# A change to a kernel

A Trainium2 kernel in raw Bass. Each change is traced through the code before it is run; then its result is given, and at the end why.

## The inputs

From the reference program:

~~~python
kernel_name = 'mk_cond_resid_d4_seqx_r8_958dd9'
~~~

The reference program's inputs, by name, type and shape:

~~~text
x: float32 [128, 32, 256]
itok_B_1_198: int32 [128]
itok_Bx257_0_4111: int32 [128, 257]
itok_B_37_3939: int32 [128]
itok_B_0_6: int32 [128]
itok_B_0_7: int32 [128]
fside_8xS_0: float32 [8, 32]
L0_cond_weights: float32 [200, 32, 32]
L1_cond_Wq: float32 [256, 256]
L1_cond_Wk: float32 [128, 256]
L1_cond_Wv: float32 [128, 256]
L1_cond_Wo: float32 [256, 256]
L1_cond_q_norm_scale: float32 [32]
L1_cond_k_norm_scale: float32 [32]
L1_cond_k_blocks: float32 [4112, 4, 16, 32]
L1_cond_v_blocks: float32 [4112, 4, 16, 32]
L2_cond_W: float32 [256, 256]
L2_cond_A: float32 [8, 16, 256]
L2_cond_Bm: float32 [8, 256, 16]
L2_cond_scalings: float32 [8]
L3_cond_weights: float32 [8, 32, 32]
~~~

## The kernel

This version passes the check below. Parts that the changes do not touch are left out, as marked.

~~~python
import numpy as np
import concourse.bass as bass
from concourse import mybir
from contextlib import ExitStack
F32 = mybir.dt.float32
I32 = mybir.dt.int32
ALU = mybir.AluOpType
ACT = mybir.ActivationFunctionType
AX = mybir.AxisListType
P = 128
B, T, D = 128, 32, 256
ROWS = B * T
BPT = P // T
TILES = ROWS // P
G, GSZ, HD = 4, 2, 32
# ... lines 16 to 18 left out
BLK = 16
# ... lines 20 to 27 left out
WS = 3
NW = B * WS
RS = 11
RSP = 12
KEYS = RS * BLK
KC = KEYS // 2
PH = 4
# ... lines 35 to 40 left out
RANK = 16
NAD = P // RANK
# ... lines 43 to 56 left out
def build(nc, a):
    ctx = ExitStack()
    with ctx:
        def sb(name, shape, dt=F32):
            return ctx.enter_context(nc.sbuf_tensor(name, shape, dt))
        def sem(name):
            return ctx.enter_context(nc.semaphore(name))
# ... lines 64 to 73 left out
        writer_keys = dram("writer_keys", [NW])
        block_rows = dram("block_rows", [NW * BLK, 2 * KV])
        block_rows_by_b = block_rows.rearrange("(b j o) e -> j b (o e)", j=WS, o=BLK)
# ... lines 77 to 81 left out
        k_slots = dram("k_slots", [2, B * RSP], I32)
        v_slots = dram("v_slots", [2, B * G * RSP], I32)
        ident = sb("ident", [P, P])
# ... lines 85 to 89 left out
        head_scale = sb("head_scale", [P, G])
# ... lines 91 to 103 left out
        slot_idx = sb("slot_idx", [P, PH, 2 * 3 + 2 * RSP], I32)
        slot_now = sb("slot_now", [P, 2 * 3 + 2 * RSP], I32)
# ... lines 106 to 108 left out
        w_idx = sb("w_idx", [P, WS], I32)
        idx_cols = sb("idx_cols", [P, 4], I32)
        arena = sb("arena", [P, 25600])
        rows_all = arena[:, 0:12288].rearrange("p (j e) -> p j e", j=WS)
        rows_kv = arena[:, 0:12288].rearrange("p (j o n e) -> p j n o e", j=WS, o=BLK, n=2)
        blk_k = arena[:, 12288:18432].rearrange("p (j e) -> p j e", j=WS)
        blk_v = arena[:, 18432:24576].rearrange("p (j e) -> p j e", j=WS)
        k_raw = arena[:, 0:6144].rearrange("p (u g o d) -> p u g o d", u=3, g=G, o=BLK)
        v_raw = arena[:, 6144:11776]
# ... lines 118 to 132 stand in the diff
        hot_w = small[:, 544:544 + NBLK]
        iota_row = small[:, 816:816 + NBLK]
        wkey_bc = small[:, 1088:1088 + NW]
        order_bc = small[:, 1472:1472 + NW]
        scrap = small[:, 1856:1856 + NW]
        m_bc = small[:, 2240:2240 + B]
        tmp_bc = small[:, 2368:2368 + B]
        read_blk = small[:, 2496:2496 + RSP]
        read_w = small[:, 2512:2512 + RSP]
        wblk = small[:, 2528:2528 + WS]
        wkey = small[:, 2532:2532 + WS]
        own_w = small[:, 2540:2540 + WS]
        limits = small[:, 2544:2553].rearrange("p (n j) -> p n j", j=WS)
# ... lines 146 to 157 left out
        same_key = small[:, 2880:2880 + NW]
        later_key = small[:, 544:544 + NW]
        table_i = sb("table_i", [P, NBLK], I32)
        kv_bc_i = sb("kv_bc_i", [P, 2, B], I32)
        r_int = sb("r_int", [P, 2 * RSP + 2 * G * RSP], I32)
# ... lines 163 to 166 left out
        PAIRS = TILES // 2
# ... lines 168 to 177 left out
        qt = [cut(at, 512).rearrange("p (h r) -> p h r", h=GSZ) for at in (6656, 7168, 1024, 4096)]
# ... lines 179 to 201 left out
        q_bd = [q_area[:, 1024 * s:1024 * s + 1024].rearrange("p (b g n) -> p b g n", b=BPT, g=G) for s in range(2)]
        oT_ph = small[:, 0:GSZ * PROWS].rearrange("p (h r) -> p h r", h=GSZ)
        low = small[:, GSZ * PROWS:GSZ * PROWS + 512]
        bank = [ctx.enter_context(nc.psum_tensor(f"bank{i}", [P, 512], F32)) for i in range(8)]
        names = """weights_in qkv_in const_in table_in kv_in idx_in w0_gath w3_gath w0_eye w3_eye w0_out w3_out w0_in w3_in b3_in
            w0_clear w3_clear row_const tab_const pool_const ident_ready pool_step held wtr_done wtr_moved w_eye dve_pre
            angles_ready act_pre dve_tab keys_out keys_back xt_in0 xt_in1 xt_in2 xt_in3 l0_done x1_ready x1_out0 x1_out1
# ... lines 209 to 215 stand in the diff
            o_moved y_done y_moved lo_done lo_moved x3_done x3_moved l3_done l3_moved out_done0 out_done1""".split()
        S = {n: sem(n) for n in names}
        block = ctx.enter_context(nc.Block())
        def rounds(do, last):
            for r in range(last):
                do(r, r % 4, lambda lo, hi=99: lo <= r < hi)
# ... lines 222 to 228 left out
        wtr = []
        for c in range(2):
            for oc in range(2):
                wtr.append((wq_n[:, oc, c * P:c * P + P],
                            wqkv[:, c, 0:D].rearrange("p (h g d) -> p g h d", h=GSZ, g=G)[:, 2 * oc:2 * oc + 2], True))
            wtr.append((wk_n[:, c * P:c * P + P], wqkv[:, c, D:D + KV], False))
            wtr.append((wv_n[:, c * P:c * P + P], wqkv[:, c, D + KV:D + 2 * KV], False))
        for oc in range(2):
            for h in range(GSZ):
                wtr.append((wo_p[:, oc, h, :],
                            woT[:, h, oc * P:oc * P + P], False))
            for c in range(2):
                wtr.append((w_n[:, oc, c * P:c * P + P], wT[:, c, oc * P:oc * P + P], False))
            wtr.append((a_n[:, oc * P:oc * P + P], aT[:, oc, :], False))
# ... lines 243 to 249 stand in the diff
                             (kv_col[:, 0:1], a["itok_B_37_3939"].rearrange("(b o) -> b o", o=1))):
                sp.dma_start(dst, src).then_inc(S["table_in"], 16)
            lens = a["itok_B_37_3939"].rearrange("(o b) -> o b", o=1)
            sp.dma_start(kv_bc_i[:, 0, :], lens.broadcast_to([P, B])).then_inc(S["kv_in"], 16)
# ... lines 254 to 259 stand in the diff
                        sp.wait_ge(S["l0_done"], r - 3)
                    sp.dma_start(xt[s4], x_rows[PAIR * r:PAIR * r + PAIR, :].rearrange("(i p) d -> p i d", p=P)
                                 ).then_inc(S[f"xt_in{s4}"], 16)
                if on(3, PAIRS + 3):
                    here = r - 3
# ... lines 265 to 271 stand in the diff
                                     (bm_n[:, 0], a["L2_cond_Bm"].rearrange("n (c p) r -> c p n r", p=P)[0]),
                                     (bm_n[:, 1], a["L2_cond_Bm"].rearrange("n (c p) r -> c p n r", p=P)[1])):
                        sp.dma_start(dst, src).then_inc(S["weights_in"], 16)
            rounds(a1, PAIRS + 3)
            for s in range(2):
                sp.wait_ge(S[f"x1_out{s}"], 16 * (PAIRS // 2))
            def a2(r, s4, on):
                if on(0, PAIRS):
                    if on(4):
                        sp.wait_ge(S["q_done"], r - 3)
                    elif on(2):
                        sp.wait_ge(S["kv_done"], PAIRS)
                    sp.dma_start(x1q[s4], x1_T.rearrange("c p r -> p c r")[:, :, PAIR * r:PAIR * r + PAIR]
                                 ).then_inc(S[f"x1_in{s4}"], 16)
# ... lines 286 to 297 stand in the diff
                for j in range(BPT):
                    sp.dma_start(w3_bd[T * j:T * j + T, :, T * j:T * j + T],
                                 w3_by_b.rearrange("(i j) (t d) -> j t i d", j=BPT, d=T)[j][:, bass.ds(ph * 8, 8), :]
                                 ).then_inc(S["w3_in"], 16)
            def store(ph, i):
                sp.wait_ge(S["l3_moved"], 8 * ph + i + 1)
                sp.dma_start(out_rows[bass.ds(ph * PROWS + i * P, P), :], o_t[i % 2]).then_inc(S[f"out_done{i % 2}"], 16)
            def load_q(ph, half):
                sp.dma_start(qT_ph[:, :, half * UROWS:(half + 1) * UROWS],
                             q_T.rearrange("h p r -> p h r")[:, :, bass.ds(ph * PROWS + half * UROWS, UROWS)]).then_inc(S[f"q_in{half}"], 16)
            def load_x1(ph, half):
                sp.dma_start(xT_ph[:, :, half * UROWS:(half + 1) * UROWS],
                             x1_T.rearrange("c p r -> p c r")[:, :, bass.ds(ph * PROWS + half * UROWS, UROWS)]
                             ).then_inc(S[f"x1_unit{half}"], 16)
            def phase(ph, later, more):
                if later:
                    sp.wait_ge(S["x3_done"], 8 * ph - 4)
                load_x1(ph, 0)
                if later:
                    for i in range(4, 8):
                        store(ph - 1, i)
                    sp.wait_ge(S["x3_done"], 8 * ph)
                load_x1(ph, 1)
                if later:
                    sp.wait_ge(S["l3_done"], 8 * ph)
                else:
                    sp.wait_ge(S["w3_clear"], 1)
                load_w3(ph)
                if more:
                    sp.wait_ge(S["qbd_ready"], 8 * ph + 4)
# ... lines 328 to 330 left out
                if more:
                    sp.wait_ge(S["qbd_ready"], 8 * ph + 8)
# ... lines 333 to 339 left out
            for s in range(2):
                sp.wait_ge(S[f"out_done{s}"], 16 * PH * 4)
        @block.gpsimd
        def _(pool):
# ... lines 344 to 362 left out
            link(g.memset(ident[:, :], 0.0))
            link(g.affine_select(out=ident[:, :], in_=ident[:, :], compare_op=ALU.not_equal, fill=1.0, base=0,
                                 pattern=[[-1, P]], channel_multiplier=1))
            g.engine_nop().then_inc(S["ident_ready"], 1)
            g.iota(order_bc, pattern=[[1, WS], [WS, B]], base=1, channel_multiplier=0,
                   allow_small_or_imprecise_dtypes=True).then_inc(S["row_const"], 1)
            g.iota(own_w, pattern=[[1, WS]], base=1, channel_multiplier=WS,
                   allow_small_or_imprecise_dtypes=True).then_inc(S["row_const"], 1)
# ... lines 371 to 377 stand in the diff
            g.indirect_dma_start(gathered[:, 1, :], None, a["L3_cond_weights"].rearrange("s c d -> s (c d)"),
                                 bass.IndirectOffsetOnAxis(ap=idx_cols[:, 1:2], axis=0),
                                 bounds_check=7, oob_is_err=False).then_inc(S["w3_gath"], 16)
# ... lines 381 to 393 stand in the diff
                                ).then_inc(S["w_eye"], 1)
                for h in range(GSZ):
                    g.tensor_copy(wo_p[:, oc, h, :].rearrange("p (g d) -> p g d", g=G),
                                  wo_n[:, oc, :].rearrange("p (g h d) -> p g h d", g=G, h=GSZ)[:, :, h, :]).then_inc(S["w_eye"], 1)
            pool.wait_ge(S["w3_gath"], 32)
            for j in range(BPT):
                m = mask_wide[T * j:T * j + T, :]
                link(g.memset(m, 0.0))
                link(g.affine_select(out=m, in_=m, compare_op=ALU.is_ge, fill=NEG, base=OFFS,
                                     pattern=[[-1, KEYS + OFFS]], channel_multiplier=1))
                link(g.affine_select(out=m, in_=m, compare_op=ALU.is_ge, fill=NEG, base=WINDOW - 1 - OFFS,
                                     pattern=[[1, KEYS + OFFS]], channel_multiplier=-1))
            pool.wait_ge(S["idx_ready"], BPT)
            pool.wait_ge(S["base_out"], 16 * WS)
            for r in range(PAIRS):
                pool.wait_ge(S["rows_ready"], r + 1)
                pool.wait_ge(S["v_copied"], r + 1)
                for i in range(2):
                    g.indirect_dma_start(block_rows, bass.IndirectOffsetOnAxis(ap=row_idx[:, 2 * r + i:2 * r + i + 1], axis=0),
                                         kv_o[r][:, i, :], None, bounds_check=NW * BLK - 1, oob_is_err=False
                                         ).then_inc(S["rows_out"], 16)
                if r == 0:
                    link(g.memset(head_scale[:, :], SCALE))
                    link(g.affine_select(out=head_scale[:, :], in_=head_scale[:, :], compare_op=ALU.is_ge, fill=0.0, base=0,
                                         pattern=[[-T, BPT]], channel_multiplier=1))
                    link(g.affine_select(out=head_scale[:, :], in_=head_scale[:, :], compare_op=ALU.is_ge, fill=0.0, base=T - 1,
# ... lines 420 to 428 stand in the diff
                              rows_kv[:, j, 1, :, :].rearrange("p o (g d) -> p g o d", g=G)).then_inc(S["v_spread"], 1)
                pool.wait_ge(S["v_spread"], j + 1)
                pool.dma_start(merged_v.rearrange("(b j) e -> j b e", j=WS)[j], blk_v[:, j, :]).then_inc(S["merged_v_out"], 16)
            pool.wait_ge(S["slots_back"], 64)
            pool.wait_ge(S["k_spread"], WS)
            def gather(n, i):
                done = ("orig_in", "merged_in")[n]
                if i < 3:
                    g.indirect_dma_start(k_raw[:, i].rearrange("p g o d -> p (g o d)"), None, (k_by_block, merged_k)[n],
                                         bass.IndirectOffsetOnAxis(ap=slot_now[:, 3 * n + i:3 * n + i + 1], axis=0),
                                         bounds_check=(CACHE, NW)[n] - 1, oob_is_err=False).then_inc(S[done], 16)
                else:
                    r = i - 3
                    c = 6 + RSP * n + r
                    g.indirect_dma_start(v_raw[:, ROW_G * r:ROW_G * (r + 1)], None, (v_by_head, merged_v_by_head)[n],
                                         bass.IndirectOffsetOnAxis(ap=slot_now[:, c:c + 1], axis=0),
                                         bounds_check=(CACHE, NW)[n] * G - 1, oob_is_err=False).then_inc(S[done], 16)
            NG = 3 + RS
            g.tensor_copy(slot_now[:, :], slot_idx[:, 0, :]).then_inc(S["slots_now"], 1)
# ... lines 448 to 451 left out
            pool.wait_ge(S["merged_k_out"], 16 * WS)
            pool.wait_ge(S["merged_v_out"], 16 * WS)
            for i in range(NG):
                gather(1, i)
            pool.wait_ge(S["qtr_done"], PAIRS)
            def phase(ph, later, more):
                for b in range(PB + 1):
                    if b < PB:
# ... lines 460 to 464 left out
                        g.tensor_tensor(masks[b % 8], mask_wide[:, bass.ds(at, KEYS)],
                                        cols[:, 15:16].broadcast_to([P, KEYS]), op=ALU.add).then_inc(S["mask_ready"], 1)
# ... lines 467 to 487 left out
        def _(pe):
# ... lines 489 to 491 left out
            for n in range(NQKV):
                if n >= 4:
                    pe.wait_ge(S["wtr_moved"], n - 3)
                nc.tensor.transpose(bank[n % 4][:, 0:P], wtr[n][0], ident[:, :]).then_inc(S["wtr_done"], 1)
            pe.wait_ge(S["wtr_moved"], NQKV)
            pe.wait_ge(S["w0_in"], 16 * 2 * BPT)
            def a1(r, s4, on):
                s = s4 % 2
                if on(0, PAIRS):
                    if on(2):
                        pe.wait_ge(S["x1_ready"], r - 1)
                    pe.wait_ge(S[f"xt_in{s4}"], 16 + 4 * (r - s4))
                    for i in range(2):
                        for c in range(2):
                            last = mm(bank[s][:, c * PAIR + i * P:c * PAIR + i * P + P], xt[s4][:, i, c * P:c * P + P],
                                      w0_bd[r // 8][:, (2 * r + i) % 16, :], start=True, stop=True)
                    last.then_inc(S["l0_done"], 1)
                if on(1, PAIRS + 1):
                    pe.wait_ge(S["x1_ready"], r)
# ... lines 511 to 513 left out
                    for i in range(2):
                        for c in range(2):
                            last = mm(bank[2 + (r - 1) % 4][:, i * 256:i * 256 + 256], x1t[1 - s][:, c, i * P:i * P + P],
                                      wqkv[:, c, D:2 * D], start=c == 0, stop=c == 1)
                    last.then_inc(S["kv_done"], 1)
# ... lines 519 to 532 stand in the diff
                    pe.wait_ge(S[f"x1_in{s4}"], 16 + 4 * (r - s4))
                    if on(4):
                        pe.wait_ge(S["dve_q"], 5 * (r - 4) + 2)
                    else:
                        pe.wait_ge(S["dve_a"], 5 * (PAIRS - 4 + r) + 2)
                        pe.wait_ge(S["v_copied"], PAIRS - 3 + r)
                    for i in range(2):
                        for c in range(2):
                            last = mm(bank[2 + s4][:, i * 256:i * 256 + 256], x1q[s4][:, c, i * P:i * P + P],
                                      wqkv[:, c, 0:D], start=c == 0, stop=c == 1)
                    last.then_inc(S["q_done"], 1)
                if on(2, PAIRS + 2):
                    pe.wait_ge(S["q_ready"], r - 1)
# ... lines 546 to 552 stand in the diff
                                                       q_o[s][:, i, h * P:h * P + P], ident[:, :])
                    last.then_inc(S["qtr_done"], 1)
            rounds(a2, PAIRS + 2)
            def finish(w, piece, first):
# ... lines 557 to 559 left out
                if what == "y":
# ... lines 561 to 565 left out
                    for h in range(GSZ):
                        last = mm(bank[5 + q][:, :], woT[:, h, q * P:q * P + P], oT_ph[:, h, r0:r0 + UROWS],
                                  start=h == 0, stop=h == GSZ - 1)
                    last.then_inc(S["y_done"], 1)
                elif what == "lo":
                    pe.wait_ge(S["y_moved"], 2 * unit + 2)
                    for c in range(2):
                        last = mm(bank[5][:, :], aT[:, c, :], xT_ph[:, c, r0:r0 + UROWS], start=c == 0, stop=c == 1)
                    last.then_inc(S["lo_done"], 1)
                elif what == "x3":
# ... lines 576 to 581 left out
                    mm(bank[6][:, 0:D], low[:, q * P:q * P + P], bT[:, :], start=False, stop=True).then_inc(S["x3_done"], 1)
                else:
                    pe.wait_ge(S["x3_moved"], 4 * unit + q + 1)
                    pe.wait_ge(S["w3_in"], 16 * BPT * turn)
                    if q or not first:
                        pe.wait_ge(S["l3_moved"], 4 * unit + q)
                    mm(bank[7][:, 0:D], w3_bd[:, 4 * half + q, :], x3[q % 2], start=True, stop=True).then_inc(S["l3_done"], 1)
# ... lines 589 to 599 left out
            def phase(ph, later, more):
# ... lines 601 to 603 left out
                for step in range(STEPS):
                    b = step
                    if b < PB:
                        if b % BPT == 0:
                            pe.wait_ge(S["qbd_ready"], 8 * ph + b // BPT + 1)
# ... lines 609 to 666 left out
        def _(dve):
# ... lines 668 to 693 left out
            v.tensor_scalar(wkey[:, 2:3], wkey[:, 2:3], -1.0, None, ALU.add).then_inc(S["dve_tab"], 1)
# ... lines 695 to 720 left out
            dve.wait_ge(S["keys_back"], 16)
# ... lines 722 to 740 left out
            dve.wait_ge(S["key_step"], 4 * WS + 1)
# ... lines 742 to 773 left out
            def rotate_heads(heads, table, at, chain):
                v.tensor_tensor(by_head(rot_c, heads), by_head(nrm, heads),
                                table[:, 0, at, :][:, :, None, :].broadcast_to([P, 2, heads, HD]), op=ALU.mult).then_inc(S[chain], 1)
# ... lines 777 to 781 left out
            def a1(r, s4, on):
                s = s4 % 2
                if on(1, PAIRS + 1):
                    dve.wait_ge(S["sq_done"], r)
                    v.reduce_sum(ssum[1 - s][:, 0:2 * G], sq[1 - s][:, 0:2 * KV].rearrange("p (h d) -> p h d", d=HD), axis=AX.X
                                 ).then_inc(S["ms_done"], 1)
                if on(2, PAIRS + 2):
# ... lines 789 to 792 left out
                    v.reciprocal(rstd[s][:, 0:2 * G], rtmp[s][:, 0:2 * G]).then_inc(S["dve_a"], 1)
                if r == 2:
                    dve.wait_ge(S["idx_turned"], 1)
                    for j in range(BPT):
                        v.tensor_copy(row_idx[T * j:T * j + T, :], bank[7][0:T, j:B:BPT]).then_inc(S["idx_ready"], 1)
# ... lines 798 to 800 left out
                if on(2, PAIRS + 2):
                    dve.wait_ge(S["dve_a"], base + 1)
                    ps = bank[2 + (s4 - 2) % 4][:, :].rearrange("p (i h d) -> p i h d", i=2, d=HD)
                    scale_heads(ps[:, :, 0:G, :], G, rstd[s][:, 0:2 * G], "dve_a")
                    dve.wait_ge(S["dve_a"], base + 2)
                    rotate_heads(G, tables, slice(2 * r - 4, 2 * r - 2), "dve_a")
                if on(6):
                    match_step(r - 6)
# ... lines 809 to 815 stand in the diff
            link(v.tensor_scalar(idx_cols[:, 3:4], kv_col[:, 1:2], 4, None, ALU.logical_shift_right))
            link(v.tensor_copy(cols[:, 2:3], idx_cols[:, 3:4]))
            link(v.tensor_scalar(adapt[:, :], n_idx_bc[:, :], cols[:, 2:3], cols[:, 0:1], ALU.is_equal, ALU.mult))
# ... lines 819 to 822 left out
            for n, t in enumerate((r_a, r_b)):
                link(v.tensor_copy(r_int[:, RSP * n:RSP * n + RSP].rearrange("p (q u) -> p q u", u=3),
                                   t.rearrange("p (u q) -> p q u", u=3)))
                for g in range(G):
                    link(v.tensor_scalar(r_int[:, 24 + 48 * n + RSP * g:24 + 48 * n + RSP * g + RSP], t, float(G), float(g),
                                         ALU.mult, ALU.add))
            v.engine_nop().then_inc(S["dve_tab"], 1)
            def a2(r, s4, on):
                s = s4 % 2
                if on(1, PAIRS + 1):
                    dve.wait_ge(S["qsq_done"], r)
                    v.reduce_sum(ssum[1 - s][:, 0:2 * H], sq[1 - s].rearrange("p (h d) -> p h d", d=HD), axis=AX.X
                                 ).then_inc(S["qms_done"], 1)
                if on(2, PAIRS + 2):
                    base = 5 * (r - 2)
                    dve.wait_ge(S["qsqrt_done"], r - 1)
                    if on(3):
                        dve.wait_ge(S["q_ready"], r - 2)
                    else:
                        dve.wait_ge(S["rows_ready"], PAIRS)
                    v.reciprocal(rstd[s], rtmp[s]).then_inc(S["dve_q"], 1)
                    dve.wait_ge(S["dve_q"], base + 1)
                    ps = bank[2 + (s4 - 2) % 4][:, :].rearrange("p (i h d) -> p i h d", i=2, d=HD)
                    scale_heads(ps, H, rstd[s], "dve_q")
                    dve.wait_ge(S["dve_q"], base + 2)
                    rotate_heads(H, q_tables, slice(2 * r - 4, 2 * r - 2), "dve_q")
                    dve.wait_ge(S["dve_q"], base + 5)
                    if on(4):
                        dve.wait_ge(S["qtr_done"], r - 3)
                    v.tensor_tensor(q_o[s].rearrange("p i n -> p (i n)"), rot_c, rot_s, op=ALU.add).then_inc(S["q_ready"], 1)
# ... lines 853 to 879 left out
            def move_keys(ph, u, later):
# ... lines 881 to 883 left out
                for o4 in (1, 3):
                    n = 4 * u + o4
                    dve.wait_ge(S["ktr_done"], 12 * ph + n + 1)
                    v.tensor_copy(
                        kT[:, :, u * 64:u * 64 + 16 * q].rearrange("p b (r o) -> p b r o", o=BLK)[:, :, :, 4 * o4:4 * o4 + 4],
                        bank[n % 2][:, :].rearrange("p (o b r) -> p b r o", o=4, r=4)[:, :, 0:q, :]).then_inc(S["ktr_moved1"], 1)
            def expand(ph, q4):
                if q4 % 4 == 0:
                    dve.wait_ge(S[f"q_in{q4 // 4}"], 16 * (ph + 1))
                if q4 >= 2:
                    dve.wait_ge(S["s_done"], ph * PB + BPT * (q4 - 1))
# ... lines 895 to 900 left out
            def phase(ph, later, more):
                for step in range(STEPS + 1):
# ... lines 903 to 939 left out
                    if b >= 0 and b % 8 == 7:
# ... lines 941 to 944 left out
                        v.tensor_copy(oT_ph[:, :, 256 * i8:256 * i8 + 256].rearrange("p h (b t) -> p b h t", b=8),
                                      bank[4][:, :].rearrange("p (b h t) -> p b h t", b=8, h=GSZ)).then_inc(S["o_moved"], 1)
# ... lines 947 to 967 left out
        def _(act):
            s_ = nc.scalar
            for n, name in enumerate(("itok_B_1_198", "itok_B_0_7")):
                act.dma_start(idx_cols[:, n:n + 1], a[name].rearrange("(b o) -> b o", o=1)).then_inc(S["idx_in"], 16)
            ones = lambda n: a[n].rearrange("(o d) -> o d", o=1)
            act.dma_start(gain[:, 0, :], ones("L1_cond_q_norm_scale").broadcast_to([P, HD])).then_inc(S["const_in"], 16)
            act.dma_start(gain[:, 1, :], ones("L1_cond_k_norm_scale").broadcast_to([P, HD])).then_inc(S["const_in"], 16)
            act.dma_start(n_idx_bc[:, :], ones("itok_B_0_6").broadcast_to([P, B])).then_inc(S["const_in"], 16)
            act.dma_start(cols[:, 0:1], a["L2_cond_scalings"].rearrange("(n o) -> n o", o=1)[:, None, :].broadcast_to([NAD, RANK, 1])
                          ).then_inc(S["const_in"], 16)
            act.wait_ge(S["w0_gath"], 16)
# ... lines 979 to 994 stand in the diff
            for half in range(2):
                s_.activation(tables[:, 0, :, 16 * half:16 * half + 16], turn_c, ACT.Sin).then_inc(S["act_pre"], 1)
# ... lines 997 to 1003 stand in the diff
                    s_.activation(dst, src, ACT.Copy).then_inc(S["wtr_moved"], 1)
            for n in range(NQKV):
                move_weight(n)
            act.wait_ge(S["w3_gath"], 32)
            s_.activation(gathered[:, 1, 0::T + 1], gathered[:, 1, 0::T + 1], ACT.Identity, bias=1.0).then_inc(S["w3_eye"], 1)
            act.wait_ge(S["w3_eye"], 1)
            act.dma_start(w3_by_b, gathered[:, 1, :]).then_inc(S["w3_out"], 16)
            act.dma_start(b3_by_b, gathered_b).then_inc(S["w3_out"], 16)
            def a1(r, s4, on):
                s = s4 % 2
# ... lines 1014 to 1020 stand in the diff
                        act.wait_ge(S["dve_a"], 5 * (r - 4) + 1)
                    s_.activation(rtmp[s][:, 0:2 * G], ssum[s][:, 0:2 * G], ACT.Sqrt, scale=1.0 / HD, bias=eps_t[:, 0:1]
                                  ).then_inc(S["sqrt_done"], 1)
                if on(0, PAIRS):
# ... lines 1025 to 1028 left out
                    elif on(0, 1):
                        act.wait_ge(S["w3_out"], 32)
                    s_.activation(x1t[s].rearrange("p c r -> p (c r)"), bank[s][:, :], ACT.Copy).then_inc(S["x1_ready"], 1)
                if on(1, PAIRS + 1):
                    act.wait_ge(S["kv_done"], r)
                    if on(3):
                        act.wait_ge(S["ms_done"], r - 2)
# ... lines 1036 to 1057 stand in the diff
                              rows_kv[:, j, 0, :, :].rearrange("p o (g d) -> p g o d", g=G), ACT.Copy).then_inc(S["k_spread"], 1)
                act.wait_ge(S["k_spread"], j + 1)
# ... lines 1060 to 1069 stand in the diff
                    act.wait_ge(S["qms_done"], r - 1)
                    if on(4):
                        act.wait_ge(S["dve_q"], 5 * (r - 4) + 1)
                    else:
                        act.wait_ge(S["dve_a"], 5 * PAIRS)
                    s_.activation(rtmp[s], ssum[s], ACT.Sqrt, scale=1.0 / HD, bias=eps_t[:, 0:1]).then_inc(S["qsqrt_done"], 1)
                if on(0, PAIRS):
                    act.wait_ge(S["q_done"], r + 1)
                    if on(2):
                        act.wait_ge(S["qms_done"], r - 1)
# ... lines 1080 to 1092 stand in the diff
                what, q = piece
                if what == "x3":
                    act.wait_ge(S["x3_done"], 4 * unit + q + 1)
                    if q > 1 or not first:
                        act.wait_ge(S["l3_done"], 4 * unit + q - 1)
                    s_.activation(x3[q % 2], bank[6][:, 0:D], ACT.Copy).then_inc(S["x3_moved"], 1)
                elif what == "l3":
# ... lines 1100 to 1102 left out
                    s_.activation(o_t[q % 2], bank[7][:, 0:D], ACT.Identity, bias=b3_all[:, bass.ds(q0 + q, 1)]
                                  ).then_inc(S["l3_moved"], 1)
            def sort_keys(ph, u, later):
# ... lines 1106 to 1111 left out
                s_.activation(k_perm[u % 2][1].rearrange("p o (g d) -> p o g d", g=G),
                     k_raw[:, u, :, 8:16, :].rearrange("p g o d -> p o g d"), ACT.Copy).then_inc(S["k_sorted0"], 1)
            def move_keys(ph, u, later):
# ... lines 1115 to 1117 left out
                for o4 in (0, 2):
                    n = 4 * u + o4
                    act.wait_ge(S["ktr_done"], 12 * ph + n + 1)
                    s_.activation(
                        kT[:, :, u * 64:u * 64 + 16 * q].rearrange("p b (r o) -> p b r o", o=BLK)[:, :, :, 4 * o4:4 * o4 + 4],
                        bank[n % 2][:, :].rearrange("p (o b r) -> p b r o", o=4, r=4)[:, :, 0:q, :], ACT.Copy).then_inc(S["ktr_moved0"], 1)
            def phase(ph, later, more):
                for step in range(STEPS + 1):
# ... lines 1126 to 1129 left out
                    if step < len(VTR):
                        for n in range(sum(VTR[:step]), sum(VTR[:step + 1])):
                            if n % 2 == 0:
# ... lines 1133 to 1136 left out
                                s_.activation(vK[0:KC, c, 4 * d4:4 * d4 + 4, :].rearrange("p d n -> p (d n)"), bank[2 + n % 3][0:KC, :],
                                              ACT.Copy).then_inc(S["vtr_moved0"], 1)
# ... lines 1139 to 1148 left out
                    if 0 <= b < PB:
# ... lines 1150 to 1154 left out
                        s_.activation(pT[b % 2][0:KC, :], bank[2 + b % 2][0:KC, :], ACT.Copy).then_inc(S["pt_moved"], 1)
# ... lines 1156 to 1187 left out
~~~

## The check

Each version is built for the chip and then run in the instruction-level simulator with its race detector on. The run must end, and the outputs must be finite and agree with the reference within bounds. A version can fail by a data race, a semaphore race, a deadlock, NaN or inf, wrong values, a read of memory that it has not written, or a refusal by the build. The simulator fills memory that was never written with NaN and refuses most reads of bytes that still belong to an earlier tile.

## Change 1, to the kernel above

~~~diff
--- before.py
+++ after.py
@@ -118,15 +118,16 @@
         kT = arena[:, 11776:17408].rearrange("p (b k) -> p b k", b=PB)
         vK = arena[:, 17408:25600].rearrange("p (c d n) -> p c d n", c=2, d=HD)
         ring = sb("ring", [P, 8032])
-        stage = ring[:, 4608:7680]
+        stage = ring[:, 4608:5632]
         wq_n = stage[:, 0:512].rearrange("p (c n) -> p c n", c=2)
         wk_n = stage[:, 512:768]
         wv_n = stage[:, 768:1024]
-        wo_n = stage[:, 1024:1536].rearrange("p (c n) -> p c n", c=2)
-        w_n = stage[:, 1536:2048].rearrange("p (c n) -> p c n", c=2)
-        a_n = stage[:, 2048:2304]
-        wo_p = stage[:, 2560:3072].rearrange("p (c h n) -> p c h n", c=2, h=GSZ)
-        bm_n = stage[:, 2304:2560].rearrange("p (c n r) -> p c n r", c=2, n=NAD)
+        late = arena[:, 20480:22528]
+        wo_n = late[:, 0:512].rearrange("p (c n) -> p c n", c=2)
+        w_n = late[:, 512:1024].rearrange("p (c n) -> p c n", c=2)
+        a_n = late[:, 1024:1280]
+        wo_p = late[:, 1536:2048].rearrange("p (c h n) -> p c h n", c=2, h=GSZ)
+        bm_n = late[:, 1280:1536].rearrange("p (c n r) -> p c n r", c=2, n=NAD)
         small = sb("small", [P, 3264])
         table = small[:, 0:TP]
         hot_r = small[:, 272:272 + NBLK]
@@ -209,7 +210,7 @@
             kv_done sq_done ms_done sqrt_done v_copied dve_a rows_ready reader_step rows_out
             key_step idx_sent idx_turned idx_ready base_sorted base_out rows_in0 rows_in1 rows_in2 k_spread v_spread
             x1_in0 x1_in1 x1_in2 x1_in3 q_done qsq_done
-            qms_done qsqrt_done dve_q q_ready qtr_done qt_ready qt_out0 qt_out1 qt_out2 qt_out3 blk_in0 blk_in1 blk_in2
+            qms_done qsqrt_done dve_q q_ready qtr_done qt_ready qt_out0 qt_out1 qt_out2 qt_out3 blk_in0 blk_in2
             merged_k_out merged_v_out slots_out slots_back q_in0 q_in1 x1_unit0 x1_unit1
             orig_in merged_in slots_now k_sorted0 k_sorted1 ktr_done ktr_moved0 ktr_moved1 vtr_done vtr_moved0
             vtr_moved1 qbd_ready mask_ready s_done shifted_done exp_done inv_done norm_done pt_done pt_moved av_done
@@ -243,7 +244,9 @@
             wtr.append((bm_n[:, oc].rearrange("p n r -> p (n r)"), bT[:, oc * P:oc * P + P], False))
         NWT = len(wtr)
         NQKV = 8
-        SPREAD_AT = 7
+        BASE = (0, 2)
+        SPREAD_AT = 5
+        WTR_AT = 4
         @block.sync
         def _(sp):
             for dst, src in ((table_i[:, :], a["itok_Bx257_0_4111"]),
@@ -254,6 +257,10 @@
             for dst, src in ((wq_n, a["L1_cond_Wq"].rearrange("(c p) d -> p c d", p=P)),
                              (wk_n, a["L1_cond_Wk"]), (wv_n, a["L1_cond_Wv"])):
                 sp.dma_start(dst, src).then_inc(S["qkv_in"], 16)
+            sp.wait_ge(S["dve_tab"], 1)
+            sp.dma_start(writer_keys.rearrange("(j b) -> b j", j=WS), wkey, allow_slow_non_contiguous=True).then_inc(S["keys_out"], 16)
+            sp.wait_ge(S["keys_out"], 16)
+            sp.dma_start(wkey_bc, writer_keys.rearrange("(o w) -> o w", o=1).broadcast_to([P, NW])).then_inc(S["keys_back"], 16)
             def a1(r, s4, on):
                 if on(0, PAIRS):
                     if on(4):
@@ -265,7 +272,7 @@
                     sp.wait_ge(S["x1_ready"], r - 2)
                     sp.dma_start(x1_T.rearrange("c p r -> p c r")[:, :, PAIR * here:PAIR * here + PAIR], x1t[here % 2]
                                  ).then_inc(S[f"x1_out{here % 2}"], 16)
-                if r == 3:
+                if r == 2:
                     for dst, src in ((wo_n, a["L1_cond_Wo"].rearrange("(c p) d -> p c d", p=P)),
                                      (w_n, a["L2_cond_W"].rearrange("(c p) d -> p c d", p=P)),
                                      (a_n, a["L2_cond_A"].rearrange("n r d -> (n r) d")),
@@ -286,12 +293,12 @@
                 if r == 3:
                     sp.wait_ge(S["w3_out"], 32)
                     sp.dma_start(b3_all[:, :], b3_by_b.rearrange("(i j) d -> (j d) i", j=BPT), allow_slow_non_contiguous=True).then_inc(S["b3_in"], 16)
-                if on(5, PAIRS + 5):
-                    here = r - 5
-                    sp.wait_ge(S["qt_ready"], r - 4)
+                if on(6, PAIRS + 6):
+                    here = r - 6
+                    sp.wait_ge(S["qt_ready"], r - 5)
                     sp.dma_start(q_T.rearrange("h p r -> p h r")[:, :, PAIR * here:PAIR * here + PAIR], qt[here % 4]
                                  ).then_inc(S[f"qt_out{here % 4}"], 16)
-            rounds(a2, PAIRS + 5)
+            rounds(a2, PAIRS + 6)
             for s in range(4):
                 sp.wait_ge(S[f"qt_out{s}"], 16 * (PAIRS // 4))
             def load_w3(ph):
@@ -371,7 +378,8 @@
             g.iota(t_io, pattern=[[1, T]], base=0, channel_multiplier=0,
                    allow_small_or_imprecise_dtypes=True).then_inc(S["row_const"], 1)
             pool.wait_ge(S["dve_tab"], 1)
-            for j in range(WS):
+            pool.wait_ge(S["w0_in"], 16 * 2 * BPT)
+            for j in BASE:
                 for dst, src in ((blk_k, k_by_block), (blk_v, v_by_block)):
                     g.indirect_dma_start(dst[:, j, :], None, src, bass.IndirectOffsetOnAxis(ap=w_idx[:, j:j + 1], axis=0),
                                          bounds_check=CACHE - 1, oob_is_err=False).then_inc(S[f"blk_in{j}"], 16)
@@ -381,13 +389,14 @@
             g.indirect_dma_start(gathered_b, None, a["fside_8xS_0"],
                                  bass.IndirectOffsetOnAxis(ap=idx_cols[:, 1:2], axis=0),
                                  bounds_check=7, oob_is_err=False).then_inc(S["w3_gath"], 16)
-            for j in range(WS):
+            for i, j in enumerate(BASE):
                 pool.wait_ge(S[f"blk_in{j}"], 32)
                 for n, blk in enumerate((blk_k, blk_v)):
                     g.tensor_copy(rows_kv[:, j, n, :, :].rearrange("p o (g d) -> p o g d", g=G),
                                   blk[:, j, :].rearrange("p (g o d) -> p o g d", g=G, o=BLK)).then_inc(S["base_sorted"], 1)
-                pool.wait_ge(S["base_sorted"], 2 * j + 2)
-                pool.dma_start(block_rows_by_b[j], rows_all[:, j, :]).then_inc(S["base_out"], 16)
+                pool.wait_ge(S["base_sorted"], 2 * i + 2)
+                for to in ((j,), (j, 1))[i]:
+                    pool.dma_start(block_rows_by_b[to], rows_all[:, j, :]).then_inc(S["base_out"], 16)
             pool.wait_ge(S["weights_in"], 16 * 5)
             for oc in range(2):
                 g.tensor_tensor(w_n[:, oc, oc * P:oc * P + P], w_n[:, oc, oc * P:oc * P + P], ident[:, :], op=ALU.add
@@ -420,9 +429,21 @@
                                          pattern=[[T, BPT]], channel_multiplier=-1))
                     g.memset(cols[:, 15:16], 0.0).then_inc(S["pool_const"], 1)
                     g.memset(w3_bd[:, :, :], 0.0).then_inc(S["w3_clear"], 1)
+            pool.wait_ge(S["dve_tab"], 2)
+            for n in range(2):
+                pool.dma_start(k_slots[n].rearrange("(b e) -> b e", e=RSP), r_int[:, RSP * n:RSP * n + RSP]).then_inc(S["slots_out"], 16)
+                pool.dma_start(v_slots[n].rearrange("(b e) -> b e", e=G * RSP),
+                               r_int[:, 24 + 48 * n:24 + 48 * n + 48]).then_inc(S["slots_out"], 16)
             pool.wait_ge(S["rows_out"], 16 * TILES)
             for j in range(WS):
                 pool.dma_start(rows_all[:, j, :], block_rows_by_b[j]).then_inc(S[f"rows_in{j}"], 16)
+            pool.wait_ge(S["slots_out"], 64)
+            for n in range(2):
+                pool.dma_start(slot_idx[:, :, 3 * n:3 * n + 3],
+                               k_slots[n].rearrange("(h p u) -> p h u", p=P, u=3)).then_inc(S["slots_back"], 16)
+                pool.dma_start(slot_idx[:, :, 6 + RSP * n:6 + RSP * n + RSP],
+                               v_slots[n].rearrange("(h p r) -> p h r", p=P, r=RSP)).then_inc(S["slots_back"], 16)
+            pool.wait_ge(S["wtr_done"], NWT)
             for j in range(WS):
                 pool.wait_ge(S[f"rows_in{j}"], 16)
                 g.tensor_copy(blk_v[:, j, :].rearrange("p (g o d) -> p g o d", g=G, o=BLK),
@@ -519,14 +540,17 @@
                 if r == 1:
                     pe.wait_ge(S["idx_sent"], 1)
                     nc.tensor.transpose(bank[7][0:T, 0:B], row_to, ident[:, :]).then_inc(S["idx_turned"], 1)
+                n = NQKV + r - WTR_AT
+                if NQKV <= n < NWT:
+                    if n == NQKV:
+                        pe.wait_ge(S["weights_in"], 16 * 5)
+                        pe.wait_ge(S["w_eye"], 6)
+                    elif n == NQKV + 1:
+                        pe.wait_ge(S["idx_ready"], BPT)
+                    else:
+                        pe.wait_ge(S["wtr_moved"], n - 1)
+                    nc.tensor.transpose(bank[6 + n % 2][:, 0:P], wtr[n][0], ident[:, :]).then_inc(S["wtr_done"], 1)
             rounds(a1, PAIRS + 1)
-            pe.wait_ge(S["weights_in"], 16 * 5)
-            pe.wait_ge(S["w_eye"], 6)
-            pe.wait_ge(S["x1_ready"], PAIRS)
-            for n in range(NQKV, NWT):
-                if n >= NQKV + 2:
-                    pe.wait_ge(S["wtr_moved"], n - 1)
-                nc.tensor.transpose(bank[n % 2][:, 0:P], wtr[n][0], ident[:, :]).then_inc(S["wtr_done"], 1)
             def a2(r, s4, on):
                 s = s4 % 2
                 if on(0, PAIRS):
@@ -546,7 +570,7 @@
                     if on(4):
                         pe.wait_ge(S["qt_ready"], r - 3)
                     elif on(2, 3):
-                        pe.wait_ge(S["idx_ready"], BPT)
+                        pe.wait_ge(S["wtr_moved"], NWT)
                     for h in range(GSZ):
                         for i in range(2):
                             last = nc.tensor.transpose(bank[6 + s][:, h * PAIR + i * P:h * PAIR + i * P + P],
@@ -809,7 +833,7 @@
                 if on(2, PAIRS + 2):
                     dve.wait_ge(S["dve_a"], base + 5)
                     if r == 2:
-                        dve.wait_ge(S["base_sorted"], 2 * WS)
+                        dve.wait_ge(S["base_sorted"], 2 * len(BASE))
                     v.tensor_tensor(kv_o[r - 2][:, :, 0:KV], rot_c[:, 0:2 * KV].rearrange("p (i n) -> p i n", i=2),
                                     rot_s[:, 0:2 * KV].rearrange("p (i n) -> p i n", i=2), op=ALU.add).then_inc(S["rows_ready"], 1)
             rounds(a1, PAIRS + 2)
@@ -979,16 +1003,12 @@
             s_.activation(gathered[:, 0, 0::T + 1], gathered[:, 0, 0::T + 1], ACT.Identity, bias=1.0).then_inc(S["w0_eye"], 1)
             act.wait_ge(S["w0_eye"], 1)
             act.dma_start(w0_by_b, gathered[:, 0, :]).then_inc(S["w0_out"], 16)
-            act.wait_ge(S["dve_tab"], 1)
-            act.dma_start(writer_keys.rearrange("(j b) -> b j", j=WS), wkey, allow_slow_non_contiguous=True).then_inc(S["keys_out"], 16)
             act.wait_ge(S["w0_out"], 16)
             act.wait_ge(S["w0_clear"], 2)
             for j in range(BPT):
                 for h in range(2):
                     act.dma_start(w0_bd[h][T * j:T * j + T, :, T * j:T * j + T],
                                   w0_by_b.rearrange("(h i j) (t d) -> h j t i d", j=BPT, h=2, d=T)[h, j]).then_inc(S["w0_in"], 16)
-            act.wait_ge(S["keys_out"], 16)
-            act.dma_start(wkey_bc, writer_keys.rearrange("(o w) -> o w", o=1).broadcast_to([P, NW])).then_inc(S["keys_back"], 16)
             act.wait_ge(S["angles_ready"], 2)
             s_.activation(tables[:, 1, :, 0:16], turn_b, ACT.Sin, scale=-1.0).then_inc(S["act_pre"], 1)
             s_.activation(tables[:, 1, :, 16:32], turn_b, ACT.Sin).then_inc(S["act_pre"], 1)
@@ -997,7 +1017,7 @@
             def move_weight(n):
                 _, dst, by_head = wtr[n]
                 act.wait_ge(S["wtr_done"], n + 1)
-                src = bank[n % (4 if n < NQKV else 2)][:, 0:P]
+                src = bank[n % 4][:, 0:P] if n < NQKV else bank[6 + n % 2][:, 0:P]
                 if by_head:
                     s_.activation(dst, src.rearrange("p (g h d) -> p g h d", g=2, h=2), ACT.Copy).then_inc(S["wtr_moved"], 1)
                 else:
@@ -1014,7 +1034,7 @@
                 if on(2, PAIRS + 2):
                     ps = bank[2 + (s4 - 2) % 4][:, :].rearrange("p (i n) -> p i n", i=2)
                     if r == 2:
-                        act.wait_ge(S["base_sorted"], 2 * WS)
+                        act.wait_ge(S["base_sorted"], 2 * len(BASE))
                     s_.activation(kv_o[r - 2][:, :, KV:2 * KV], ps[:, :, KV:2 * KV], ACT.Copy).then_inc(S["v_copied"], 1)
                     act.wait_ge(S["ms_done"], r - 1)
                     if on(4):
@@ -1036,22 +1056,9 @@
                     ps = bank[2 + (s4 - 1) % 4][:, :].rearrange("p (i n) -> p i n", i=2)
                     s_.activation(sq[1 - s][:, 0:2 * KV].rearrange("p (i n) -> p i n", i=2), ps[:, :, 0:KV], ACT.Square
                                   ).then_inc(S["sq_done"], 1)
+                if NQKV <= NQKV + r - WTR_AT - 1 < NWT:
+                    move_weight(NQKV + r - WTR_AT - 1)
             rounds(a1, PAIRS + 2)
-            for n in range(NQKV, NWT):
-                move_weight(n)
-            def slots_out():
-                act.wait_ge(S["dve_tab"], 2)
-                for n in range(2):
-                    act.dma_start(k_slots[n].rearrange("(b e) -> b e", e=RSP), r_int[:, RSP * n:RSP * n + RSP]).then_inc(S["slots_out"], 16)
-                    act.dma_start(v_slots[n].rearrange("(b e) -> b e", e=G * RSP),
-                                 r_int[:, 24 + 48 * n:24 + 48 * n + 48]).then_inc(S["slots_out"], 16)
-            def slots_back():
-                act.wait_ge(S["slots_out"], 64)
-                for n in range(2):
-                    act.dma_start(slot_idx[:, :, 3 * n:3 * n + 3],
-                                 k_slots[n].rearrange("(h p u) -> p h u", p=P, u=3)).then_inc(S["slots_back"], 16)
-                    act.dma_start(slot_idx[:, :, 6 + RSP * n:6 + RSP * n + RSP],
-                                 v_slots[n].rearrange("(h p r) -> p h r", p=P, r=RSP)).then_inc(S["slots_back"], 16)
             def spread_keys(j):
                 act.wait_ge(S[f"rows_in{j}"], 16)
                 s_.activation(blk_k[:, j, :].rearrange("p (g o d) -> p g o d", g=G, o=BLK),
@@ -1060,10 +1067,6 @@
                 act.dma_start(merged_k.rearrange("(b j) e -> j b e", j=WS)[j], blk_k[:, j, :]).then_inc(S["merged_k_out"], 16)
             def a2(r, s4, on):
                 s = s4 % 2
-                if r == 1:
-                    slots_out()
-                if r == 2:
-                    slots_back()
                 if SPREAD_AT <= r < SPREAD_AT + WS:
                     spread_keys(r - SPREAD_AT)
                 if on(2, PAIRS + 2):
@@ -1080,13 +1083,13 @@
                     else:
                         act.wait_ge(S["ms_done"], PAIRS)
                     s_.activation(sq[s], bank[2 + s4][:, :], ACT.Square).then_inc(S["qsq_done"], 1)
-                if on(2, PAIRS + 2):
-                    act.wait_ge(S["qtr_done"], r - 1)
-                    here = (s4 - 2) % 4
-                    if on(6):
-                        act.wait_ge(S[f"qt_out{here}"], 4 * (r - 2 - here))
-                    s_.activation(qt[here].rearrange("p h r -> p (h r)"), bank[6 + s][:, :], ACT.Copy).then_inc(S["qt_ready"], 1)
-            rounds(a2, PAIRS + 2)
+                if on(3, PAIRS + 3):
+                    act.wait_ge(S["qtr_done"], r - 2)
+                    here = (s4 - 3) % 4
+                    if on(7):
+                        act.wait_ge(S[f"qt_out{here}"], 4 * (r - 3 - here))
+                    s_.activation(qt[here].rearrange("p h r -> p (h r)"), bank[7 - s][:, :], ACT.Copy).then_inc(S["qt_ready"], 1)
+            rounds(a2, PAIRS + 3)
             act.wait_ge(S["b3_in"], 16)
             def finish(w, piece, first):
                 unit, q0 = w
~~~

### Trace

**Step 1. The hunks.**
1. `stage` shrinks to ring 4608:5632; `wo_n`, `w_n`, `a_n`, `wo_p`, `bm_n` move to `late` = arena 20480:22528.
2. `blk_in1` leaves the names.
3. New `BASE = (0, 2)`, `SPREAD_AT = 5`, `WTR_AT = 4`.
4. The key round trip (`keys_out`, `keys_back`) moves from act to sp.
5. Late weight loads go at a1 `r == 2`.
6. sp stores `qt` one round later.
7. Pool waits `w0_in`, then gathers base blocks 0 and 2.
8. Base sorting covers two blocks; rows of j=2 also fill slot 1.
9. The slot round trip moves to pool, with a wait on `wtr_done`.
10. PE late transposes interleave into a1 on banks 6 and 7; the a2 guard becomes `wtr_moved`.
11. `base_sorted` thresholds change on DVE and act.
12. Act moves late weights in a1, drops the slot code and copies `qt` a round later.

**Step 2. Does `late` collide with anything printed?** `blk_v` is arena 18432:24576 in three pieces of 2048, so `blk_v[:, 1, :]` is exactly 20480:22528. `BASE` omits 1, so no base gather writes it. Sub-slices are 0:512, 512:1024, 1024:1280, 1280:1536 and 1536:2048, disjoint and inside 2048. `blk_v[:, 1]` is written later by the pool spread, now behind `pool.wait_ge(S["wtr_done"], NWT)`. The transposes are the last readers; pool's own `w_eye` work is upstream of them. The placement of `kv_o` is left out.

**Step 3. Is the early load at `r == 2` guarded?** The old load followed the r=3 wait on `x1_ready` 1. The new one follows sp's `wait_ge(S["dve_tab"], 1)` and `keys_out`. The old base gather into the same bytes also followed `dve_tab` 1. No earlier user of those bytes is printed, though aliases in the omitted lines cannot be excluded.

**Step 4. Is slot 1's base content right?** The write is T = 32 rows with BLK = 16. From offset o, it covers 16-o rows of block 0, all 16 of block 1 and o rows of block 2. Block 1 is therefore always overwritten whole, and any finite filler serves. The filler DMAs are (0), then (2, 1): three completions, 48 = `16 * WS`, which pool awaits before the first row scatter. The j=2 read of `rows_all` is ordered by `base_sorted` 4. The key matching lines are partly omitted; nothing printed there changes.

**Step 5. Counts on `base_sorted`.** Trip i=0 gives 2 and trip i=1 gives 4. Pool waits 2 and 4; DVE and act wait `2 * len(BASE)` = 4. No remaining name uses `blk_in1`.

**Step 6. Can the sp key trip or the `w0_in` wait block?** sp issues its table, kv and qkv loads first, then waits for `dve_tab` 1, which nothing printed makes depend on `xt`. DVE's `keys_back` wait comes after that increment. Two stages on DRAM `writer_keys` are separated by `keys_out` 16, as dependent DMAs need. `w0_in` 128 comes from act: `w0_gath`, `w0_eye`, `w0_out`, `w0_clear`. No printed pool instruction after the new wait supplies these; the `w0_clear` increments are in omitted lines.

**Step 7. PE transposes in a1.** PAIRS = 16. NWT = 8 + 2*(2+2+1+1) = 20. So n = r+4: r=4 gives 8, r=15 gives 19, inside 17 rounds. n=8 uses bank 6 after `weights_in` 80 (five DMAs) and `w_eye` 6 (3 per `oc`). n=9 uses bank 7 after `idx_ready`, so DVE has finished reading the turned index there. n=10 waits for `wtr_moved` 9, meaning n=8 has left bank 6. n=19 waits for 18, so n=17 has left bank 7. The other a1 banks are 0 to 5.

**Step 8. Act side and a cycle?** `move_weight(r + 3)` runs at r=5..16 of 18 rounds. At r=5 it needs `wtr_done` 9, from PE r=4. PE r=6 needs `wtr_moved` 9, from the end of act r=5; act r=5 needs `l0_done` 6 and `kv_done` 5, both before PE's r=5 transpose. At PE r=15, count 18 comes from act r=14. There is no cycle. Pool reaches `w_eye` without any PE result. The destinations `woT`, `wT`, `aT`, `bT` are declared in omitted lines and are now written during a1; this remains an open risk.

**Step 9. Removed PE waits.** `x1_ready` PAIRS is still met at a1 r=16 through `pe.wait_ge(S["x1_ready"], r)`. In a2 r=2 the wait for `wtr_moved` 20 frees banks 6 and 7; `idx_ready` was already taken at n=9.

**Step 10. `qt` shift.** At act r=3: pair 0, `qtr_done` 1, bank 7-1 = 6; PE put pair 0 in bank 6 at r=2. At r=10: pair 7, slot 3, bank 7, `qt_out3` 4*(10-3-3) = 16, which is pair 3's store. At r=18: pair 15, `qtr_done` 16, bank 7, slot 3, wait 48. sp stores pair r-6 on `qt_ready` r-5, so r=21 waits for 16. PE at r=4 needs `qt_ready` 1 from act r=3, which needs `q_done` 4 from PE r=3. sp's store of pair 3 at r=9 needs act r=6. All are ahead of their waiters. The last copies precede act's phase work, and `y` into bank 6 depends on that phase through `pt_moved`.

**Step 11. Slot trip on pool.** DVE reaches `dve_tab` 2 before a2. Pool stores four (64), loads rows, waits `slots_out` 64, then issues four loads; `slots_back` 64 is awaited before `slot_now`. Sizes: `k_slots` 1536 = 4*128*3, dtypes I32 on both sides, so there is no cast. DRAM readback is ordered by the full count. Could act's earlier `spread_keys` at r=5 starve? It waits for `rows_in0`, which needs `rows_out` from a1 data and `dve_tab` 2, not act a2. `blk_k` (12288:18432) does not touch `late`.

**Step 12. Weighing.** No fault appears. The riskiest access is `late` sharing bytes with `blk_v[:, 1]`; `BASE` skipping 1 and the `wtr_done` NWT wait close it. The remaining doubt is aliasing in omitted lines, chiefly the earlier writes of `woT` and its fellows. The forecast is a pass.

Verdict before the run: it passes the check (chance of passing: 84 in 100).

### Result

The version passed the check. It also gave the right result on a Trainium2 chip.

## Why change 1 passed

A near version failed with a data race:

~~~text
PsumBankConflict: PSUM bank conflict (core 0): Activation READ(bank6) and the earlier PE WRITE(bank6) both use PSUM bank 6, partitions 0-31, and nothing orders them: the earlier instruction is PE instruction #55 and engine Activation is only synchronized with PE instructions through #54.
Prior Instruction I-2743 :  PE Matmult out=[dt.float32@bank6_set+128:[[512, 128], [1, 128]]] in=[dt.float32@ident_set:[[128, 128], [1, 128]], dt.float32@arena_set+22144:[[25600, 128], [1, 128]]] start_tensor_calc=True stop_tensor_calc=True is_transpose=True tile_size=(128, 128) tile_position=(0, 0)  update:S[wtr_done]++1
[cut]
~~~

From that version to this one (the hunks that bear on the fault; 2 others are left out):

~~~diff
--- before.py
+++ after.py
@@ -545,7 +546,9 @@
                         pe.wait_ge(S["weights_in"], 16 * 5)
                         pe.wait_ge(S["w_eye"], 6)
-                    elif n >= NQKV + 2:
+                    elif n == NQKV + 1:
+                        pe.wait_ge(S["idx_ready"], BPT)
+                    else:
                         pe.wait_ge(S["wtr_moved"], n - 1)
-                    nc.tensor.transpose(bank[6][:, P * (n % 2):P * (n % 2) + P], wtr[n][0], ident[:, :]).then_inc(S["wtr_done"], 1)
+                    nc.tensor.transpose(bank[6 + n % 2][:, 0:P], wtr[n][0], ident[:, :]).then_inc(S["wtr_done"], 1)
             rounds(a1, PAIRS + 1)
             def a2(r, s4, on):
@@ -569,5 +572,4 @@
                     elif on(2, 3):
                         pe.wait_ge(S["wtr_moved"], NWT)
-                        pe.wait_ge(S["idx_ready"], BPT)
                     for h in range(GSZ):
                         for i in range(2):
@@ -1016,5 +1018,5 @@
                 _, dst, by_head = wtr[n]
                 act.wait_ge(S["wtr_done"], n + 1)
-                src = bank[n % 4][:, 0:P] if n < NQKV else bank[6][:, P * (n % 2):P * (n % 2) + P]
+                src = bank[n % 4][:, 0:P] if n < NQKV else bank[6 + n % 2][:, 0:P]
                 if by_head:
                     s_.activation(dst, src.rearrange("p (g h d) -> p g h d", g=2, h=2), ACT.Copy).then_inc(S["wtr_moved"], 1)
~~~

The easiest place to break is the pair of PSUM banks used by the late weight transposes, because PE writes one result while act copies the previous one. Here transpose n goes to `bank[6 + n % 2]`, and for n of 10 or more `pe.wait_ge(S["wtr_moved"], n - 1)` shows that n-2 has left that bank. Act's possible concurrent read of n-1 is in the other bank.

The near version kept every late transpose in `bank[6]` and separated them only by columns, `P * (n % 2)`. Its message names a PE write at `bank6_set+128` from arena 22144. That is 20480 + 1536 + 128, so `wo_p[:, 0, 1, :]`, n=9. No wait for a `wtr_moved` count of 9 preceded n=9 there. The activation is likely `move_weight(8)`, reading columns 0 to 127 of the same bank. From n=10 the wait for a `wtr_moved` count of n-1 would still have left the read of n-1 unordered with the write of n.

The deciding rule is that two engines must be ordered per bank and 32-partition quadrant, whatever the columns. The message applies it, and the Trainium skill's PSUM page states it, with a hardware error on trn2. Moving n=9 to bank 7 adds a DVE reader of the turned index, which `pe.wait_ge(S["idx_ready"], BPT)` closes. In a2, `wtr_moved` at `NWT` covers both banks.

The trace in hindsight. The forecast was right. Step 7 decided it: it recounts n=8 to 19, places them alternately in banks 6 and 7, and closes bank 7 with `idx_ready` and later reuse with `wtr_moved`. Step 8 confirms the act side: `move_weight(r + 3)` at r=5 to 16, with no cycle. 

Step 12 ranks the `late` and `blk_v[:, 1]` overlap as riskiest; the near run shows that the shared bank was the closer danger. Steps 2, 3, 6 and 8 left aliases or increments in left-out lines open, and step 10's link through `pt_moved` rests on lines partly left out. The checker's pass and the correct chip result leave no failure seen from these.

To carry over. When PE transposes and their evacuation by another engine are interleaved through a small PSUM ring, check that the slots are separate banks, not columns of one bank, and that each bank's previous reader on any engine, here DVE's index read, is waited for before its first reuse.
